# Re-slotting the transposes, projections and evictions of the FFN attention stream across the tensor, vector and scalar engines

A Trainium2 kernel in raw Bass for eight cores, reviewed for correctness before it was run.

## The reference

~~~python
import numpy as np
import jax
import jax.numpy as jnp
def _softmax(x, axis=-1):
    return jax.nn.softmax(x, axis=axis)
def _gelu(x):
    return jax.nn.gelu(x, approximate=True)
def _silu(x):
    return jax.nn.silu(x)
def _sigmoid(x):
    return jax.nn.sigmoid(x)
def _layernorm(x, axis=-1, eps=1e-5):
    m = jnp.mean(x, axis=axis, keepdims=True)
    v = jnp.var(x, axis=axis, keepdims=True)
    return (x - m) / jnp.sqrt(v + eps)
def _scatter_add(tgt, idx, src, axis=0):
    return tgt.at[idx].add(src)
def _segment_sum(src, seg, n):
    return jax.ops.segment_sum(src, seg, n)
kernel_name = 'mk_recurrent_d1_jaxref_1024_a44f46'
def setup_inputs(seed: int = 0):
    np.random.seed(seed)
    _w = jnp.asarray
    def _L0_attn_setup():
        import jax, jax.numpy as jnp
        import numpy as np
        B, S, D, H = (4, 2048, 1024, 16)
        HD = D // H
        LN_EPS = 1e-05
        KERN_EPS = 1e-06
        def kernel_func(q, k):
            scores = jnp.einsum('bhqd,bhkd->bhqk', q, k) / jnp.sqrt(jnp.asarray(HD, q.dtype))
            w = jax.nn.relu(scores)
            return w / (jnp.sum(w, axis=-1, keepdims=True) + KERN_EPS)
        key = jax.random.key(seed)
        k1, k2, k3 = jax.random.split(key, 3)
        scale = 1.0 / np.sqrt(D)
        return {'x': jax.random.normal(k1, (B, S, D), dtype=jnp.float32), 'w_qkv': jax.random.normal(k2, (D, 3 * D), dtype=jnp.float32) * scale, 'w_out': jax.random.normal(k3, (D, D), dtype=jnp.float32) * scale, 'b_out': jnp.zeros((D,), dtype=jnp.float32), 'gamma': jnp.ones((D,), dtype=jnp.float32), 'beta': jnp.zeros((D,), dtype=jnp.float32)}
    _L0_attn_in = _L0_attn_setup()
    def _L0_ffn_setup():
        import jax, jax.numpy as jnp
        import numpy as np
        DIM = 1024
        DEPTH = 2
        HEADS = 8
        DIM_HEAD = 64
        WINDOW = 512
        INNER = HEADS * DIM_HEAD
        HID = int(DIM * 4 * 2 / 3)
        B, N = (2, 8192)
        QK_SCALE = 8.0
        def shift_token(t):
            t1, t2 = jnp.split(t, 2, axis=-1)
            t2 = jnp.pad(t2, ((0, 0), (1, 0), (0, 0)))[:, :-1]
            return jnp.concatenate([t1, t2], axis=-1)
        def l2norm(t):
            return t / jnp.clip(jnp.linalg.norm(t, axis=-1, keepdims=True), 1e-12)
        def rotate_half(x):
            x1, x2 = jnp.split(x, 2, axis=-1)
            return jnp.concatenate([-x2, x1], axis=-1)
        def rotary_xpos(q, k):
            n = q.shape[-2]
            half_idx = jnp.arange(0, DIM_HEAD, 2, dtype=jnp.float32)
            inv_freq = 1.0 / 10000.0 ** (half_idx / DIM_HEAD)
            t = jnp.arange(n, dtype=jnp.float32)
            freqs = t[:, None] * inv_freq[None, :]
            freqs = jnp.concatenate([freqs, freqs], axis=-1)
            base = (half_idx + 0.4 * DIM_HEAD) / (1.4 * DIM_HEAD)
            power = (t - n // 2) / float(WINDOW // 2)
            scale = base[None, :] ** power[:, None]
            scale = jnp.concatenate([scale, scale], axis=-1)
            cos, sin = (jnp.cos(freqs), jnp.sin(freqs))
            q = q * cos * scale + rotate_half(q) * sin * scale
            k = k * cos / scale + rotate_half(k) * sin / scale
            return (q, k)
        def local_attention(q, k, v):
            b, h, n, d = q.shape
            w = n // WINDOW
            bq = q.reshape(b, h, w, WINDOW, d) * QK_SCALE
            bk = k.reshape(b, h, w, WINDOW, d)
            bv = v.reshape(b, h, w, WINDOW, d)
            def look_around(t):
                p = jnp.pad(t, ((0, 0), (0, 0), (1, 0), (0, 0), (0, 0)))
                return jnp.concatenate([p[:, :, :w], p[:, :, 1:]], axis=3)
            bk, bv = (look_around(bk), look_around(bv))
            bt = jnp.arange(n).reshape(w, WINDOW)
            btp = jnp.pad(bt, ((1, 0), (0, 0)), constant_values=-1)
            btk = jnp.concatenate([btp[:w], btp[1:]], axis=1)
            sim = jnp.einsum('bhwid,bhwjd->bhwij', bq, bk)
            i = bt[:, :, None]
            j = btk[:, None, :]
            mask = (i < j) | (i > j + WINDOW) | (j == -1)
            sim = jnp.where(mask, -jnp.finfo(sim.dtype).max, sim)
            attn = jax.nn.softmax(sim, axis=-1)
            out = jnp.einsum('bhwij,bhwjd->bhwid', attn, bv)
            return out.reshape(b, h, n, d)
        def _layer(x, wqkv, qs, ksc, wo, lg, lb, w1, b1, w2, b2):
            b, n, _ = x.shape
            h = shift_token(x)
            qkv = h @ wqkv
            q, k, v = jnp.split(qkv, 3, axis=-1)
            to_heads = lambda t: t.reshape(b, n, HEADS, DIM_HEAD).transpose(0, 2, 1, 3)
            q, k, v = (to_heads(q), to_heads(k), to_heads(v))
            q = l2norm(q) * qs
            k = l2norm(k) * ksc
            q, k = rotary_xpos(q, k)
            o = local_attention(q, k, v)
            o = o.transpose(0, 2, 1, 3).reshape(b, n, INNER)
            x = x + o @ wo
            h = shift_token(x)
            mu = h.mean(-1, keepdims=True)
            var = h.var(-1, keepdims=True)
            h = (h - mu) / jnp.sqrt(var + 1e-05) * lg + lb
            h = h @ w1 + b1
            a, g = jnp.split(h, 2, axis=-1)
            h = a * jax.nn.gelu(g, approximate=False)
            x = x + h @ w2 + b2
            return x
        key = jax.random.key(seed)
        ks = jax.random.split(key, 6)
        return {'x': jax.random.normal(ks[0], (B, N, DIM), jnp.float32), 'wqkv': jax.random.normal(ks[1], (DEPTH, DIM, 3 * INNER), jnp.float32) * 0.02, 'q_scale': jnp.ones((DEPTH, DIM_HEAD), jnp.float32), 'k_scale': jnp.ones((DEPTH, DIM_HEAD), jnp.float32), 'wo': jax.random.normal(ks[2], (DEPTH, INNER, DIM), jnp.float32) * 0.02, 'ln_g': jnp.ones((DEPTH, DIM), jnp.float32), 'ln_b': jnp.zeros((DEPTH, DIM), jnp.float32), 'w1': jax.random.normal(ks[3], (DEPTH, DIM, 2 * HID), jnp.float32) * 0.02, 'b1': jnp.zeros((DEPTH, 2 * HID), jnp.float32), 'w2': jax.random.normal(ks[4], (DEPTH, HID, DIM), jnp.float32) * 0.02, 'b2': jnp.zeros((DEPTH, DIM), jnp.float32)}
    _L0_ffn_in = _L0_ffn_setup()
    _d = {
        "L0_attn_x": _L0_attn_in["x"],
        "L0_attn_w_qkv": _L0_attn_in["w_qkv"],
        "L0_attn_w_out": _L0_attn_in["w_out"],
        "L0_attn_b_out": _L0_attn_in["b_out"],
        "L0_attn_gamma": _L0_attn_in["gamma"],
        "L0_attn_beta": _L0_attn_in["beta"],
        "L0_ffn_wqkv": _L0_ffn_in["wqkv"],
        "L0_ffn_q_scale": _L0_ffn_in["q_scale"],
        "L0_ffn_k_scale": _L0_ffn_in["k_scale"],
        "L0_ffn_wo": _L0_ffn_in["wo"],
        "L0_ffn_ln_g": _L0_ffn_in["ln_g"],
        "L0_ffn_ln_b": _L0_ffn_in["ln_b"],
        "L0_ffn_w1": _L0_ffn_in["w1"],
        "L0_ffn_b1": _L0_ffn_in["b1"],
        "L0_ffn_w2": _L0_ffn_in["w2"],
        "L0_ffn_b2": _L0_ffn_in["b2"],
    }
    _x0 = _d["L0_attn_x"]
    _d["L0_attn_x"] = jax.random.normal(jax.random.fold_in(jax.random.key(seed), 1), (8, 2048, 1024), dtype=_x0.dtype)
    del _x0
    return _d
def reference(L0_attn_x, L0_attn_w_qkv, L0_attn_w_out, L0_attn_b_out, L0_attn_gamma, L0_attn_beta, L0_ffn_wqkv, L0_ffn_q_scale, L0_ffn_k_scale, L0_ffn_wo, L0_ffn_ln_g, L0_ffn_ln_b, L0_ffn_w1, L0_ffn_b1, L0_ffn_w2, L0_ffn_b2):
    def _L0_attn_ref(x, w_qkv, w_out, b_out, gamma, beta):
        import jax, jax.numpy as jnp
        import numpy as np
        B, S, D, H = (4, 2048, 1024, 16)
        HD = D // H
        LN_EPS = 1e-05
        KERN_EPS = 1e-06
        def kernel_func(q, k):
            scores = jnp.einsum('bhqd,bhkd->bhqk', q, k) / jnp.sqrt(jnp.asarray(HD, q.dtype))
            w = jax.nn.relu(scores)
            return w / (jnp.sum(w, axis=-1, keepdims=True) + KERN_EPS)
        Bx, Sx, _ = x.shape
        qkv = (x @ w_qkv).reshape(Bx, Sx, H, 3 * HD)
        q, k, v = jnp.split(qkv, 3, axis=-1)
        q = q.transpose(0, 2, 1, 3)
        k = k.transpose(0, 2, 1, 3)
        v = v.transpose(0, 2, 1, 3)
        attn = kernel_func(q, k)
        out = jnp.einsum('bhqk,bhkd->bhqd', attn, v)
        out = out.transpose(0, 2, 1, 3).reshape(Bx, Sx, D)
        out = out @ w_out + b_out
        y = x + out
        mu = jnp.mean(y, axis=-1, keepdims=True)
        var = jnp.var(y, axis=-1, keepdims=True)
        return (y - mu) * jax.lax.rsqrt(var + LN_EPS) * gamma + beta
    def _L0_ffn_ref(x, wqkv, q_scale, k_scale, wo, ln_g, ln_b, w1, b1, w2, b2):
        import jax, jax.numpy as jnp
        import numpy as np
        DIM = 1024
        DEPTH = 2
        HEADS = 8
        DIM_HEAD = 64
        WINDOW = 512
        INNER = HEADS * DIM_HEAD
        HID = int(DIM * 4 * 2 / 3)
        B, N = (2, 8192)
        QK_SCALE = 8.0
        def shift_token(t):
            t1, t2 = jnp.split(t, 2, axis=-1)
            t2 = jnp.pad(t2, ((0, 0), (1, 0), (0, 0)))[:, :-1]
            return jnp.concatenate([t1, t2], axis=-1)
        def l2norm(t):
            return t / jnp.clip(jnp.linalg.norm(t, axis=-1, keepdims=True), 1e-12)
        def rotate_half(x):
            x1, x2 = jnp.split(x, 2, axis=-1)
            return jnp.concatenate([-x2, x1], axis=-1)
        def rotary_xpos(q, k):
            n = q.shape[-2]
            half_idx = jnp.arange(0, DIM_HEAD, 2, dtype=jnp.float32)
            inv_freq = 1.0 / 10000.0 ** (half_idx / DIM_HEAD)
            t = jnp.arange(n, dtype=jnp.float32)
            freqs = t[:, None] * inv_freq[None, :]
            freqs = jnp.concatenate([freqs, freqs], axis=-1)
            base = (half_idx + 0.4 * DIM_HEAD) / (1.4 * DIM_HEAD)
            power = (t - n // 2) / float(WINDOW // 2)
            scale = base[None, :] ** power[:, None]
            scale = jnp.concatenate([scale, scale], axis=-1)
            cos, sin = (jnp.cos(freqs), jnp.sin(freqs))
            q = q * cos * scale + rotate_half(q) * sin * scale
            k = k * cos / scale + rotate_half(k) * sin / scale
            return (q, k)
        def local_attention(q, k, v):
            b, h, n, d = q.shape
            w = n // WINDOW
            bq = q.reshape(b, h, w, WINDOW, d) * QK_SCALE
            bk = k.reshape(b, h, w, WINDOW, d)
            bv = v.reshape(b, h, w, WINDOW, d)
            def look_around(t):
                p = jnp.pad(t, ((0, 0), (0, 0), (1, 0), (0, 0), (0, 0)))
                return jnp.concatenate([p[:, :, :w], p[:, :, 1:]], axis=3)
            bk, bv = (look_around(bk), look_around(bv))
            bt = jnp.arange(n).reshape(w, WINDOW)
            btp = jnp.pad(bt, ((1, 0), (0, 0)), constant_values=-1)
            btk = jnp.concatenate([btp[:w], btp[1:]], axis=1)
            sim = jnp.einsum('bhwid,bhwjd->bhwij', bq, bk)
            i = bt[:, :, None]
            j = btk[:, None, :]
            mask = (i < j) | (i > j + WINDOW) | (j == -1)
            sim = jnp.where(mask, -jnp.finfo(sim.dtype).max, sim)
            attn = jax.nn.softmax(sim, axis=-1)
            out = jnp.einsum('bhwij,bhwjd->bhwid', attn, bv)
            return out.reshape(b, h, n, d)
        def _layer(x, wqkv, qs, ksc, wo, lg, lb, w1, b1, w2, b2):
            b, n, _ = x.shape
            h = shift_token(x)
            qkv = h @ wqkv
            q, k, v = jnp.split(qkv, 3, axis=-1)
            to_heads = lambda t: t.reshape(b, n, HEADS, DIM_HEAD).transpose(0, 2, 1, 3)
            q, k, v = (to_heads(q), to_heads(k), to_heads(v))
            q = l2norm(q) * qs
            k = l2norm(k) * ksc
            q, k = rotary_xpos(q, k)
            o = local_attention(q, k, v)
            o = o.transpose(0, 2, 1, 3).reshape(b, n, INNER)
            x = x + o @ wo
            h = shift_token(x)
            mu = h.mean(-1, keepdims=True)
            var = h.var(-1, keepdims=True)
            h = (h - mu) / jnp.sqrt(var + 1e-05) * lg + lb
            h = h @ w1 + b1
            a, g = jnp.split(h, 2, axis=-1)
            h = a * jax.nn.gelu(g, approximate=False)
            x = x + h @ w2 + b2
            return x
        for l in range(DEPTH):
            x = _layer(x, wqkv[l], q_scale[l], k_scale[l], wo[l], ln_g[l], ln_b[l], w1[l], b1[l], w2[l], b2[l])
        return x
    x = L0_attn_x
    xn = _layernorm(x, axis=-1)
    s = _L0_attn_ref(xn, L0_attn_w_qkv, L0_attn_w_out, L0_attn_b_out, L0_attn_gamma, L0_attn_beta)
    g = _silu(_L0_ffn_ref(xn, L0_ffn_wqkv, L0_ffn_q_scale, L0_ffn_k_scale, L0_ffn_wo, L0_ffn_ln_g, L0_ffn_ln_b, L0_ffn_w1, L0_ffn_b1, L0_ffn_w2, L0_ffn_b2))
    x = x + s * g
    return x
~~~

## The kernel before

This version passed the check below.

Parts that the change does not touch are left out, as marked.

~~~python
import numpy as np
import ml_dtypes
import concourse.bass as bass
import concourse.mybir as mybir
from concourse.bass_utils import run_bass_kernel_spmd
F32 = mybir.dt.float32
BF16 = mybir.dt.bfloat16
AF = mybir.ActivationFunctionType
ALU = mybir.AluOpType
AX = mybir.AxisListType
S = 2048
NT = 16
D = 1024
KT = 8
HA = 16
HF = 8
HD = 64
INNER = 512
HID = 2730
HID_T = 22
WIN = 512
NEG = -1.0e30
QK_SCALE = 8.0
LN_EPS = 1e-5
XRING = 5
# ... lines 26 to 33 left out
class Map:
# ... lines 35 to 40 left out
    def take(self, name, elems, dtype):
        size = (elems * (4 if dtype == F32 else 2) + 63) // 64 * 64
        for i, (off, have) in enumerate(self.room):
            if have >= size:
                self.room[i:i + 1] = [(off + size, have - size)] if have > size else []
                self.held[name] = (off, size)
                self.t[name] = self.nc.alloc_sbuf_tensor_at(name, [128, elems], dtype, offset=off)
                return self.t[name][:, :]
        raise MemoryError(f"{name}: {size}; {self.room}")
    def give(self, *names):
# ... lines 51 to 54 left out
        for off, size in self.room:
            if merged and merged[-1][0] + merged[-1][1] == off:
                merged[-1] = (merged[-1][0], merged[-1][1] + size)
            else:
                merged.append((off, size))
        self.room = merged
def host_constants():
    c = {}
    c["ident"] = np.eye(128, dtype=ml_dtypes.bfloat16)
    r = np.arange(128)[:, None]
    cc = np.arange(128)[None, :]
# ... lines 66 to 122 left out
SIGNALS = (
# ... lines 124 to 128 left out
    "z_in0", "z_in1", "z_in2", "z_in3", "wf_in", "wo_in", "tab_in", "tab_set", "lb_in",
    "zT_zero", "kz_zero", "sh_zero", "zb_set", "zt_mm", "zt_ev", "qk_mm", "v_mm", "v_ev", "sq_set", "ss_set",
    "rn_set", "qk_set", "t2_set", "c_set", "tok_set", "qt_mm", "qt_ev",
    "s_mm", "s5_mm", "m_set", "x_set", "t_mm", "e_set", "av_mm2", "on_set", "ot_mm", "ot_ev", "wo_mm", "d_set",
    "sh_in0", "sh_in1", "l_var", "l_rstd", "l_norm", "l_mul", "l_set", "ht_mm", "ht_ev",
    "b_in", "w1_in0", "w1_in1", "w1_in2", "w1_in3", "w2_in0", "w2_in1",
    "ag_mm", "gel_set", "h4_set", "w_mm", "w_ev", "w_zadd",
# ... lines 136 to 142 left out
def plan(nc):
# ... lines 144 to 158 left out
    for n, shp in ins.items():
        dr[n] = nc.dram_tensor(n, shp, F32, kind="ExternalInput").ap()
    dr["masks"] = nc.dram_tensor("masks", [128, 256], BF16, kind="ExternalInput").ap()
    dr["ident"] = nc.dram_tensor("ident", [128, 128], BF16, kind="ExternalInput").ap()
    dr["out"] = nc.dram_tensor("out", [S, D], F32, kind="ExternalOutput").ap()
    for n, w, dt in (("xn", D, F32), ("s", D, F32)):
        dr["scr_" + n] = nc.dram_tensor("scr_" + n, [S, w], dt, kind="Internal").ap()
    k.sem = {n: nc.semaphore(n).__enter__() for n in SIGNALS}
    k.ps = nc.alloc_psum_tensor("psum", [128, 4096], F32)[:, :]
    m = Map(nc)
    k.b = b = {}
    def take(name, elems, dt):
        b[name] = m.take(name, elems, dt)
    take("ident", 128, BF16)
    take("eps", 2, F32)
    take("xmv", 2 * NT, F32)
# ... lines 175 to 209 left out
    temps = (("kz", 2 * 4 * 6 * 128, BF16), ("vr", 7 * 512, BF16), ("qr", 2 * 512, BF16), ("lg", D, F32),
             ("lb", D, F32), ("zb", D, BF16), ("zT", 2 * KT * 129, BF16), ("qk", D, F32), ("sq", D, F32),
             ("tok", D, BF16), ("attn", 3 * 640, BF16), ("atT", 2 * 640, BF16), ("on", 512, BF16),
             ("oT", 512, BF16), ("sh", 2 * 512, F32), ("aw", 512, F32), ("h2b", D, BF16), ("masks", 256, BF16),
             ("qkg", 128, F32), ("qkgs", 128, F32), ("ss", 32, F32), ("nm", 4, F32), ("sums", 16, F32),
# ... lines 215 to 239 left out
def p0_sync(e, k):
    s, dr, b = k.sem, k.dr, k.b
    xr = three(b["xr"], XRING)
    for t in range(NT):
        if t == 1:
            e.dma_start(b["ident"][:, :], dr["ident"]).then_inc(s["const_in"], 16)
        if t >= XRING:
            e.wait_ge(s[f"xn_out{t % XRING}"], 16 * (t // XRING))
# ... lines 248 to 260 left out
def p0_tensor(e, k):
    s, b = k.sem, k.b
    xT, xb = three(b["xnT"], KT), three(b["xb"], 2)
    wv = three(b["w0"], KT)
    ident = b["ident"]
    def turn(t):
        if t >= 2:
            e.wait_ge(s["xT_ev"], t - 1)
        e.wait_ge(s["x_cast"], t + 1)
        tp = three(bank(k, 6 + t % 2).bitcast(BF16), KT)
        for kk in range(KT):
            ins = e.transpose(tp[:, kk, :], xb[:, t % 2, kk * 128:(kk + 1) * 128], ident)
        ins.then_inc(s["xT_mm"], 1)
    e.wait_ge(s["const_in"], 16)
    turn(0)
    turn(1)
    e.wait_ge(s["wv_in"], 16)
    for t in range(NT):
        e.wait_ge(s["xT_ev"], t + 1)
        if t >= 3:
            e.wait_ge(s["qkv_act"], t - 2)
        for kk in range(KT):
            for nch in range(2):
                ins = e.matmul(bank(k, 2 * (t % 3) + nch), xT[:, kk, t * 128:(t + 1) * 128],
                               wv[:, kk, nch * 512:(nch + 1) * 512], start=(kk == 0), stop=(kk == KT - 1))
        ins.then_inc(s["qkv_mm"], 1)
        if t + 2 < NT:
            turn(t + 2)
def p0_vector(e, k):
    s, b = k.sem, k.b
# ... lines 291 to 347 left out
def p1_tensor(e, k):
# ... lines 349 to 351 left out
    for g in range(16, 48):
        j, m, half = (g - 16) // 16, (g % 16) // 2, g % 2
        w = three(b[("w1", "w0")[j]], KT)
        if g == 16:
            e.wait_ge(s["wq_in"], 16)
        elif g == 32:
            e.wait_ge(s["wk_in"], 16)
        if g - 3 < 16:
            e.wait_ge(s["qkv_act"], g - 2)
        elif (g - 3) % 2 == 0:
            e.wait_ge(s["qkv_dve"], (g - 19) // 2 + 1)
        else:
            e.wait_ge(s["qkv_act"], 16 + (g - 19) // 2 + 1)
        for kk in range(KT):
            for nch in range(2):
                c = half * 1024 + nch * 512
                ins = e.matmul(bank(k, 2 * (g % 3) + nch), w[:, kk, m * 128:(m + 1) * 128],
                               xT[:, kk, c:c + 512], start=(kk == 0), stop=(kk == KT - 1))
        ins.then_inc(s["qkv_mm"], 1)
def p1_vector(e, k):
    s, b = k.sem, k.b
    qT, kT = three(b["qTa"], KT), three(b["kTa"], KT)
    for g in range(16, 48, 2):
        m = (g % 16) // 2
        e.wait_ge(s["qkv_mm"], g + 1)
        if g < 32:
            e.tensor_scalar(qT[:, m, 0:1024], bank(k, 2 * (g % 3), 2), 0.125, None,
                            ALU.mult).then_inc(s["qkv_dve"], 1)
        else:
            e.tensor_copy(kT[:, m, 0:1024], bank(k, 2 * (g % 3), 2)).then_inc(s["qkv_dve"], 1)
def p1_scalar(e, k):
    s, b = k.sem, k.b
    qT, kT = three(b["qTa"], KT), three(b["kTa"], KT)
    for g in range(17, 48, 2):
        m = (g % 16) // 2
        e.wait_ge(s["qkv_mm"], g + 1)
        if g < 32:
            e.activation(qT[:, m, 1024:2048], bank(k, 2 * (g % 3), 2), AF.Copy,
                         scale=0.125).then_inc(s["qkv_act"], 1)
        else:
            e.activation(kT[:, m, 1024:2048], bank(k, 2 * (g % 3), 2), AF.Copy).then_inc(s["qkv_act"], 1)
def proj_before(g):
    return max(0, (g - 7) // 2)
def ring_item(i):
    g = i // 16
    return 48 + i + (proj_before(g) if i % 16 >= 2 else proj_before(g - 1))
def ring_proj(n):
    g = 9 + 2 * n
    return 48 + 16 * g + 2 + n if g < 32 else 48 + 512 + n
def xn_stored(e, s):
    for t in range(XRING):
        e.wait_ge(s[f"xn_out{t}"], 16 * ((NT - t + XRING - 1) // XRING))
def p2_tensor(e, k):
# ... lines 405 to 411 left out
    def pair_free(r):
        if r - 3 < 48:
            if (r - 3) % 2 == 0:
                e.wait_ge(s["qkv_dve"], (r - 19) // 2 + 1)
            else:
                e.wait_ge(s["qkv_act"], 16 + (r - 19) // 2 + 1)
            return
        kind, n = holder[r - 3]
        if kind == "proj":
            e.wait_ge(s["y_ev"], n + 1)
        elif n % 2 == 0:
            e.wait_ge(s["ev_dve"], n // 2 + 1)
        else:
            e.wait_ge(s["ev_act"], n // 2 + 1)
    def scores(i):
# ... lines 427 to 434 left out
    def weigh(i):
        g, t = i // 16, i % 16
        if i % 2 == 0:
            e.wait_ge(s["ev_dve"], i // 2 + 1)
        else:
            e.wait_ge(s["ev_act"], i // 2 + 1)
        if t == 0 and g >= 1:
# ... lines 442 to 447 left out
    def project(n):
        pair = 2 * (ring_proj(n) % 3)
        pair_free(ring_proj(n))
        e.wait_ge(s["o_set"], 16 * (n // 4 + 1))
        for kk in range(KT):
            for nch in range(2):
                ins = e.matmul(bank(k, pair + nch), qT[:, kk, tile_rows(n)], wo[:, kk, nch * 512:(nch + 1) * 512],
                               start=(kk == 0), stop=(kk == KT - 1))
        ins.then_inc(s["y_mm"], 1)
    e.wait_ge(s["ones_set"], 1)
# ... lines 458 to 576 left out
def p2_gpsimd(e, k):
# ... lines 578 to 599 left out
    for g in range(32):
# ... lines 601 to 613 left out
        if g >= 8 and g % 2 == 0:
            y_norm((g - 8) // 2)
        ahead = (1 if g % 2 else 0) if g < 28 else (1, 2, 2, 0)[g - 28]
        for n in range(biased, biased + (ahead if g >= 7 else 0)):
            y_bias(n)
            biased = n + 1
# ... lines 620 to 626 left out
    e.wait_ge(s["qkv_mm"], 48)
    for n in ("gamma_a", "beta_a", "bout_a"):
        e.dma_start(b[n][:, :], dr[n].broadcast_to([128, D])).then_inc(s["gb_in"], 16)
    xn_stored(e, s)
    def load(n):
        e.dma_start(b[f"yx{n % 6}"], dr["scr_xn"][tile_rows(n), :]).then_inc(s[f"xc_in{n % 6}"], 16)
    def store(n):
        e.wait_ge(s["s_set"], n + 1)
        e.dma_start(dr["scr_s"][tile_rows(n), :], b[f"yx{n % 6}"]).then_inc(s[f"s_out{n % 6}"], 16)
    for n in range(6):
        load(n)
    for n in range(12):
        store(n)
        if n + 6 < NT:
            e.wait_ge(s[f"s_out{n % 6}"], 16 * (n // 6 + 1))
            load(n + 6)
    e.wait_ge(s["av_mm"], 512)
    load_constants(e, k, 0)
    e.wait_ge(s["o_set"], 64)
    load_z(e, k, range(4))
    for n in range(12, NT):
        store(n)
STEPS = range(-3, NT + 4)
def is_tile(t):
    return 0 <= t < NT
def span(a):
    return min(a, 4) + 1
def stream_free(e, k, l):
    if l == 0:
        e.wait_ge(k.sem["av_mm"], 512)
    else:
        e.wait_ge(k.sem["w_zadd"], NT * l)
def score_bank(u):
    return 3 + 2 * (u % 2)
def turned(k, u):
    return bank(k, score_bank(u), 2).bitcast(BF16)[:, 1280:1920]
def t_tensor(e, k, l):
    s, b = k.sem, k.b
    T0, U0 = NT * l, 128 * l
    ident = b["ident"]
    zb, tok, on, h2b = three(b["zb"], KT), three(b["tok"], KT), three(b["on"], 4), three(b["h2b"], KT)
    zT = b["zT"].rearrange("p (b k c) -> p b k c", b=2, k=KT)
    wf, wo = three(b["wf"], KT), three(b["wo"], 4)
    qr = b["qr"].rearrange("p (b g c) -> p b g c", b=2, g=4)
    kz = b["kz"].rearrange("p (r g s c) -> p r g s c", r=2, g=4, s=6)
    vr = three(b["vr"], 7)
    attn, atT, oT = three(b["attn"], 3), three(b["atT"], 2), three(b["oT"], 4)
    masks = three(b["masks"], 2)
    wide = bank(k, 0, 2)
    turn = three(bank(k, 2).bitcast(BF16), KT)
    def z_turn(t, part):
        if part == 0:
            e.wait_ge(s["zb_set"], T0 + t + 1)
            if t >= 4:
                e.wait_ge(s["ot_ev"], T0 + t - 3)
            elif t >= 2:
                e.wait_ge(s["qt_ev"], T0 + t - 1)
            elif t == 1:
                e.wait_ge(s["v_ev"], T0 + 1)
        for kk in range(4 * part, 4 * part + 4):
            ins = e.transpose(turn[:, kk, :], zb[:, kk, :], ident)
        if part:
            ins.then_inc(s["zt_mm"], 1)
    def project(t, j, out, part):
        for kk in range(4 * part, 4 * part + 4):
            lo = 1 if kk < 4 else 0
            ins = e.matmul(out, zT[:, t % 2, kk, lo:lo + 128], wf[:, kk, j * 512:(j + 1) * 512],
                           start=(kk == 0), stop=(kk == KT - 1))
        return ins
    def v(t, part):
        if part == 0:
            if t == 0:
                e.wait_ge(s["wf_in"], 16 * (l + 1))
            e.wait_ge(s["zt_ev"], T0 + t + 1)
            if t >= 6:
                e.wait_ge(s["ht_ev"], T0 + t - 5)
        ins = project(t, 2, bank(k, 2), part)
        if part:
            ins.then_inc(s["v_mm"], 1)
    def qk(t, j, part):
        if j == 0 and part == 0:
            e.wait_ge(s["zt_ev"], T0 + t + 1)
            if t >= 1:
                e.wait_ge(s["qk_set"], T0 + t)
            if t >= 4:
                e.wait_ge(s["d_set"], T0 + t - 3)
        ins = project(t, j, wide[:, j * 512:(j + 1) * 512], part)
        if part:
            ins.then_inc(s["qk_mm"], 1)
    def qk_turn(t, part):
        if part == 0:
            e.wait_ge(s["tok_set"], T0 + t + 1)
            if t + 1 < NT:
                e.wait_ge(s["v_ev"], T0 + t + 2)
            else:
                e.wait_ge(s["ht_ev"], T0 + t - 4)
        for kk in range(4 * part, 4 * part + 4):
            ins = e.transpose(turn[:, kk, :], tok[:, kk, :], ident)
        if part:
            ins.then_inc(s["qt_mm"], 1)
    def o_turn(t, part):
        if part == 0:
            e.wait_ge(s["on_set"], T0 + t + 1)
            if t + 2 < NT:
                e.wait_ge(s["qt_ev"], T0 + t + 3)
            else:
                e.wait_ge(s["ht_ev"], T0 + t - 2)
            for g in range(4):
                ins = e.transpose(turn[:, g, :], on[:, g, :], ident)
            ins.then_inc(s["ot_mm"], 1)
    def out_project(t, part):
        if part == 0:
            if t == 0:
                e.wait_ge(s["wo_in"], 16 * (l + 1))
            e.wait_ge(s["ot_ev"], T0 + t + 1)
            if t + 3 < NT:
                e.wait_ge(s["qk_set"], T0 + t + 4)
            else:
                e.wait_ge(s["d_set"], T0 + t)
        for g in range(4):
            ins = e.matmul(wide[:, part * 512:(part + 1) * 512], oT[:, g, :], wo[:, g, part * 512:(part + 1) * 512],
                           start=(g == 0), stop=(g == 3))
        if part:
            ins.then_inc(s["wo_mm"], 1)
    def h_turn(t, part):
        if part == 0:
            e.wait_ge(s["l_set"], T0 + t + 1)
            if t + 6 < NT:
                e.wait_ge(s["zt_ev"], T0 + t + 7)
            elif t + 2 < NT:
                e.wait_ge(s["ot_ev"], T0 + t + 3)
            else:
                e.wait_ge(s["ht_ev"], T0 + t)
        for kk in range(4 * part, 4 * part + 4):
            ins = e.transpose(turn[:, kk, :], h2b[:, kk, :], ident)
        if part:
            ins.then_inc(s["ht_mm"], 1)
    def side(a, h, part):
        if h == 0 and is_tile(a + 2):
            v(a + 2, part)
        elif h in (1, 2) and is_tile(a + 2):
            qk(a + 2, h - 1, part)
        elif h == 3 and is_tile(a + 1):
            qk_turn(a + 1, part)
        elif h == 4 and is_tile(a - 1):
            o_turn(a - 1, part)
        elif h == 5 and is_tile(a + 3):
            z_turn(a + 3, part)
        elif h == 6 and is_tile(a - 1):
            out_project(a - 1, part)
        elif h == 7 and is_tile(a - 3):
            h_turn(a - 3, part)
    def keys(u, j, m, stop):
        a, h = u // 8, u % 8
        slot = (a - span(a) + 1 + j) % 6
        return e.matmul(bank(k, score_bank(u), 2)[:, j * 128:(j + m) * 128], qr[:, a % 2, h // 2, :],
                        kz[:, h % 2, h // 2, slot:slot + m, :], start=True, stop=stop)
    def mask(u, j, which):
        return e.matmul(bank(k, score_bank(u), 2)[:, j * 128:(j + 1) * 128], ident, masks[:, which, :],
                        start=False, stop=True)
    def scores(u):
        a, h = u // 8, u % 8
        n = span(a)
        if h == 0:
            e.wait_ge(s["qt_ev"], T0 + a + 1)
        if u >= 2:
            e.wait_ge(s["x_set"], U0 + u - 1)
        if n == 5:
            keys(u, 0, 1, False)
            mask(u, 0, 0)
            first, last = 1, 4
        else:
            keys(u, n - 1, 1, False)
            ins = mask(u, n - 1, 1)
            first, last = 0, n - 1
        while first < last:
            m = min(last - first, 6 - (a - n + 1 + first) % 6)
            ins = keys(u, first, m, True)
            first += m
        ins.then_inc(s["s_mm"], 1)
    def own_scores(u):
        if span(u // 8) == 5:
            if u >= 2:
                e.wait_ge(s["e_set"], U0 + u - 1)
            keys(u, 4, 1, False)
            mask(u, 4, 1).then_inc(s["s5_mm"], 1)
    def weight_turn(u):
        e.wait_ge(s["x_set"], U0 + u + 1)
        if u >= 2:
            e.wait_ge(s["e_set"], U0 + u - 1)
        for j in range(span(u // 8)):
            ins = e.transpose(turned(k, u)[:, tile_rows(j)], attn[:, u % 3, tile_rows(j)], ident)
        ins.then_inc(s["t_mm"], 1)
    def weigh(u):
        a, h = u // 8, u % 8
        n = span(a)
        e.wait_ge(s["e_set"], U0 + u + 1)
        if h == 0:
            e.wait_ge(s["v_ev"], T0 + a + 1)
            if a >= 1:
                e.wait_ge(s["on_set"], T0 + a)
        for j in range(n):
            ins = e.matmul(bank(k, 7)[:, h * 64:(h + 1) * 64], atT[:, u % 2, tile_rows(j)],
                           vr[:, (a - n + 1 + j) % 7, h * 64:(h + 1) * 64], start=(j == 0), stop=(j == n - 1))
        ins.then_inc(s["av_mm2"], 1)
    stream_free(e, k, l)
    if l == 0:
        e.wait_ge(s["ua_set"], 32)
        e.wait_ge(s["ub_set"], 32)
        e.wait_ge(s["y_ev"], NT)
    e.wait_ge(s["kz_zero"], l + 1)
    for a in STEPS:
        if a == 0:
            scores(0)
            scores(1)
        for h in range(8):
            u = 8 * a + h
            if is_tile(a):
                weight_turn(u)
                if u + 2 < 128:
                    scores(u + 2)
            if 1 <= u <= 128 and (is_tile(a) or h == 0):
                weigh(u - 1)
            side(a, h, 0)
            if is_tile(a) and u + 2 < 128:
                own_scores(u + 2)
            side(a, h, 1)
def t_vector(e, k, l, own):
    s, b = k.sem, k.b
    T0, U0 = NT * l, 128 * l
    atT, nm, sums = three(b["atT"], 2), b["nm"], three(b["sums"], 2)
    rs, on = b["rs"], b["on"]
    zt, sh, aw = three(b["z"], NT), three(b["sh"], 2), b["aw"]
    lbn = b["lbn"].rearrange("p (b c d) -> p b c d", b=2, c=2)
    lmv = three(b["lmv"], 2)
    qk, sq, ss = b["qk"], b["sq"], three(b["ss"], 2)
    ts = b["ts"].rearrange("p (t j o r d) -> p t j o r d", t=NT, j=2, o=1, r=2)
    wide = bank(k, 0, 2)
    def evict(u):
        w = span(u // 8) * 128
        e.wait_ge(s["t_mm"], U0 + u + 1)
        if u >= 2:
            e.wait_ge(s["av_mm2"], U0 + u - 1)
        e.tensor_copy(atT[:, u % 2, 0:w], turned(k, u)[:, 0:w]).then_inc(s["e_set"], 1)
    def top(u):
        w = span(u // 8) * 128
        e.wait_ge(s["s_mm"], U0 + u + 1)
        if span(u // 8) == 5:
            e.wait_ge(s["s5_mm"], 96 * l + u - 31)
        e.tensor_reduce(nm[:, u % 4:u % 4 + 1], bank(k, score_bank(u), 2)[:, 0:w], axis=AX.X, op=ALU.max,
                        negate=True).then_inc(s["m_set"], 1)
    def o_norm(t):
        e.wait_ge(s["av_mm2"], U0 + 8 * (t + 1))
        if t >= 1:
            e.wait_ge(s["on_set"], T0 + t)
        own.mark(e.reciprocal(rs, sums[:, t % 2, :]))
        own.settle()
        if t >= 1:
            e.wait_ge(s["ot_mm"], T0 + t)
        e.tensor_tensor(on.rearrange("p (h d) -> p h d", h=8), bank(k, 7).rearrange("p (h d) -> p h d", h=8),
                        rs.rearrange("p (h o) -> p h o", o=1).broadcast_to([128, 8, HD]),
                        ALU.mult).then_inc(s["on_set"], 1)
    def l_stats(t):
        e.wait_ge(s[f"sh_in{t % 2}"], sh_count(l, t))
        if t >= 2:
            e.wait_ge(s["l_norm"], 2 * (T0 + t - 1))
        own.mark(e.bn_stats(lbn[:, t % 2, 0, :], zt[:, t, 0:512]))
        own.mark(e.bn_stats(lbn[:, t % 2, 1, :], sh[:, t % 2, :]))
        own.settle()
        e.bn_aggr(lmv[:, t % 2, 0:2], lbn[:, t % 2, :, :].rearrange("p c d -> p (c d)")).then_inc(s["l_var"], 1)
    def l_norm(t):
        e.wait_ge(s["l_rstd"], T0 + t + 1)
        if t >= 1:
            e.wait_ge(s["l_set"], T0 + t)
        mu, r = lmv[:, t % 2, 0:1], lmv[:, t % 2, 2:3]
        e.tensor_scalar(aw, zt[:, t, 0:512], mu, r, ALU.subtract, ALU.mult).then_inc(s["l_norm"], 1)
        e.tensor_scalar(sh[:, t % 2, :], sh[:, t % 2, :], mu, r, ALU.subtract, ALU.mult).then_inc(s["l_norm"], 1)
    def squares(t):
        e.wait_ge(s["sq_set"], T0 + t + 1)
        own.mark(e.reduce_sum(ss[:, 0, :], sq.rearrange("p (h d) -> p h d", h=16), axis=AX.X))
        own.settle()
        e.tensor_scalar(ss[:, 0, :], ss[:, 0, :], 1e-24, None, ALU.max).then_inc(s["ss_set"], 1)
    def qk_norm(t):
        e.wait_ge(s["rn_set"], T0 + t + 1)
        if t >= 1:
            e.wait_ge(s["tok_set"], T0 + t)
        e.tensor_tensor(qk.rearrange("p (h d) -> p h d", h=16), wide.rearrange("p (h d) -> p h d", h=16),
                        ss[:, 1, :].rearrange("p (h o) -> p h o", o=1).broadcast_to([128, 16, HD]),
                        ALU.mult).then_inc(s["qk_set"], 1)
    def sines(t):
        e.wait_ge(s["tab_set"], 2 * (l + 1))
        e.wait_ge(s["qk_set"], T0 + t + 1)
        q5 = qk.rearrange("p (j h r d) -> p j h r d", j=2, h=8, r=2)
        s5 = sq.rearrange("p (j h r d) -> p j h r d", j=2, h=8, r=2)
        for j in range(2):
            for r in range(2):
                e.tensor_tensor(s5[:, j, :, r, :], q5[:, j, :, 1 - r, :],
                                ts[:, t, j, :, r, :].broadcast_to([128, 8, 32]), ALU.mult).then_inc(s["t2_set"], 1)
    def residual(t):
        e.wait_ge(s["wo_mm"], T0 + t + 1)
        e.tensor_tensor(zt[:, t, :], zt[:, t, :], wide, ALU.add).then_inc(s["d_set"], 1)
    stream_free(e, k, l)
    for a in STEPS:
        if a == 0:
            top(0)
            top(1)
        for h in range(8):
            u = 8 * a + h
            if is_tile(a):
                evict(u)
            if h == 0 and is_tile(a - 1):
                o_norm(a - 1)
            elif h == 1 and is_tile(a - 3):
                l_stats(a - 3)
            elif h == 3 and is_tile(a - 3):
                l_norm(a - 3)
            elif h == 4 and is_tile(a + 2):
                squares(a + 2)
            elif h == 5 and is_tile(a + 2):
                qk_norm(a + 2)
            elif h == 6 and is_tile(a + 2):
                sines(a + 2)
            elif h == 7 and is_tile(a - 1):
                residual(a - 1)
            if is_tile(a) and u + 2 < 128:
                top(u + 2)
def sh_count(l, t):
    return 32 * (8 * l + t // 2 + 1) - (16 * (l + 1) if t % 2 == 0 else 0)
def t_scalar(e, k, l, own):
    s, b = k.sem, k.b
    T0, U0 = NT * l, 128 * l
    attn, nm, sums = three(b["attn"], 3), b["nm"], three(b["sums"], 2)
    sq, ss, lmv = b["sq"], three(b["ss"], 2), three(b["lmv"], 2)
    zT = b["zT"].rearrange("p (b k c) -> p b k c", b=2, k=KT)
    kz = b["kz"].rearrange("p (r g s c) -> p r g s c", r=2, g=4, s=6)
    qr = b["qr"].rearrange("p (b g c) -> p b g c", b=2, g=4)
    vr, oT, h2T = three(b["vr"], 7), three(b["oT"], 4), three(b["h2T"], KT)
    turn = three(bank(k, 2).bitcast(BF16), KT)
    def weights(u):
        a, h = u // 8, u % 8
        w = span(a) * 128
        e.wait_ge(s["m_set"], U0 + u + 1)
        if u >= 3:
            e.wait_ge(s["t_mm"], U0 + u - 2)
        e.activation(attn[:, u % 3, 0:w], bank(k, score_bank(u), 2)[:, 0:w], AF.Exp, bias=nm[:, u % 4:u % 4 + 1],
                     accum_out=sums[:, a % 2, h:h + 1]).then_inc(s["x_set"], 1)
    def h_evict(t):
        e.wait_ge(s["ht_mm"], T0 + t + 1)
        e.activation(h2T[:, :, tile_rows(t)], turn, AF.Copy).then_inc(s["ht_ev"], 1)
    def square(t):
        e.wait_ge(s["qk_mm"], 2 * (T0 + t + 1))
        if t >= 1:
            e.wait_ge(s["tok_set"], T0 + t)
        e.activation(sq, bank(k, 0, 2), AF.Square).then_inc(s["sq_set"], 1)
    def l_rstd(t):
        e.wait_ge(s["l_var"], T0 + t + 1)
        own.mark(e.activation(lmv[:, t % 2, 2:3], lmv[:, t % 2, 1:2], AF.Ln, bias=b["eps"][:, 0:1]))
        own.settle()
        e.activation(lmv[:, t % 2, 2:3], lmv[:, t % 2, 2:3], AF.Exp, scale=-0.5).then_inc(s["l_rstd"], 1)
    def v_evict(t):
        e.wait_ge(s["v_mm"], T0 + t + 1)
        e.activation(vr[:, t % 7, :], bank(k, 2), AF.Copy).then_inc(s["v_ev"], 1)
    def r_norm(t):
        e.wait_ge(s["ss_set"], T0 + t + 1)
        if t >= 1:
            e.wait_ge(s["qk_set"], T0 + t)
        own.mark(e.activation(ss[:, 1, :], ss[:, 0, :], AF.Ln))
        own.settle()
        e.activation(ss[:, 1, :], ss[:, 1, :], AF.Exp, scale=-0.5).then_inc(s["rn_set"], 1)
    def o_evict(t):
        e.wait_ge(s["ot_mm"], T0 + t + 1)
        if t >= 1:
            e.wait_ge(s["wo_mm"], T0 + t)
        e.activation(oT, turn[:, 0:4, :], AF.Copy).then_inc(s["ot_ev"], 1)
    def qk_evict(t):
        e.wait_ge(s["kz_zero"], l + 1)
        e.wait_ge(s["qt_mm"], T0 + t + 1)
        e.activation(qr[:, t % 2, :, :], turn[:, 0:4, :], AF.Copy)
        e.activation(kz[0:64, 0, :, t % 6, :], turn[0:64, 4:8, :], AF.Copy)
        e.activation(kz[64:128, 1, :, t % 6, :], turn[64:128, 4:8, :], AF.Copy).then_inc(s["qt_ev"], 1)
    def z_evict(t):
        e.wait_ge(s["zt_mm"], T0 + t + 1)
        if t == 0:
            e.wait_ge(s["zT_zero"], l + 1)
        e.activation(zT[:, (t + 1) % 2, 4:8, 0:1], turn[:, 4:8, 127:128], AF.Copy)
        e.activation(zT[:, t % 2, :, 1:129], turn, AF.Copy).then_inc(s["zt_ev"], 1)
    stream_free(e, k, l)
    for a in STEPS:
        if a == 0:
            weights(0)
            weights(1)
        for h in range(8):
            u = 8 * a + h
            if h == 0 and is_tile(a - 4):
                h_evict(a - 4)
            elif h == 1 and is_tile(a + 2):
                v_evict(a + 2)
            elif h == 2 and is_tile(a - 3):
                l_rstd(a - 3)
            elif h == 3 and is_tile(a + 2):
                square(a + 2)
            elif h == 4 and is_tile(a + 1):
                qk_evict(a + 1)
            elif h == 5:
                if is_tile(a - 1):
                    o_evict(a - 1)
                if is_tile(a + 2):
                    r_norm(a + 2)
            elif h == 6 and is_tile(a + 3):
                z_evict(a + 3)
            if is_tile(a) and u + 2 < 128:
                weights(u + 2)
def t_gpsimd(e, k, l):
    s, b, dr = k.sem, k.b, k.dr
    T0 = NT * l
    zt, sh, aw, h2b = three(b["z"], NT), three(b["sh"], 2), b["aw"], b["h2b"]
    zT = b["zT"].rearrange("p (b k c) -> p b k c", b=2, k=KT)
    tc, ts = b["tc"].rearrange("p (t c) -> p t c", t=NT), b["ts"].rearrange("p (t c) -> p t c", t=NT)
    qk, sq, tok = b["qk"], b["sq"], b["tok"]
    lg, lb = b["lg"], b["lb"]
    def cast(t):
        if l == 0:
            e.wait_ge(s[f"z_in{t % 4}"], 16 * (t // 4 + 1))
        if t >= 1:
            e.wait_ge(s["zt_mm"], T0 + t)
        e.tensor_copy(b["zb"], zt[:, t, :]).then_inc(s["zb_set"], 1)
    def scale_shift(t):
        if t == 0:
            e.wait_ge(s["lb_in"], 16 * (l + 1))
        e.wait_ge(s["l_norm"], 2 * (T0 + t + 1))
        for j, x in ((0, aw), (1, sh[:, t % 2, :])):
            e.tensor_tensor(x, x, lg[:, j * 512:(j + 1) * 512], ALU.mult).then_inc(s["l_mul"], 1)
        if t >= 1:
            e.wait_ge(s["ht_mm"], T0 + t)
        for j, x in ((0, aw), (1, sh[:, t % 2, :])):
            e.wait_ge(s["l_mul"], 2 * (T0 + t) + j + 1)
            ins = e.tensor_tensor(h2b[:, j * 512:(j + 1) * 512], x, lb[:, j * 512:(j + 1) * 512], ALU.add)
        ins.then_inc(s["l_set"], 1)
    def rotate(t):
        e.wait_ge(s["t2_set"], 4 * (T0 + t + 1))
        q4 = qk.rearrange("p (j h d) -> p j h d", j=2, h=8)
        for j in range(2):
            c = tc[:, t, j * 64:(j + 1) * 64].rearrange("p (o d) -> p o d", o=1).broadcast_to([128, 8, HD])
            e.tensor_tensor(q4[:, j, :, :], q4[:, j, :, :], c, ALU.mult).then_inc(s["c_set"], 1)
        e.wait_ge(s["c_set"], 2 * (T0 + t + 1))
        if t >= 1:
            e.wait_ge(s["qt_mm"], T0 + t)
        e.tensor_tensor(tok, qk, sq, ALU.add).then_inc(s["tok_set"], 1)
    stream_free(e, k, l)
    e.memset(b["kz"], 0.0).then_inc(s["kz_zero"], 1)
    e.memset(zT[:, 0, 4:8, 0:1], 0.0).then_inc(s["zT_zero"], 1)
    e.memset(sh[0:1, 0, :], 0.0).then_inc(s["sh_zero"], 1)
    e.wait_ge(s["sh_zero"], l + 1)
    for a in STEPS:
        if is_tile(a + 3):
            cast(a + 3)
        if a == -3:
            e.wait_ge(s["tab_in"], 16 * 6 * (l + 1))
            for x, g in ((tc, b["qkg"]), (ts, b["qkgs"])):
                e.tensor_tensor(x, x, g.rearrange("p (o c) -> p o c", o=1).broadcast_to([128, NT, 128]),
                                ALU.mult).then_inc(s["tab_set"], 1)
# ... lines 1088 to 1102 left out
def t_sync(e, k, l):
# ... lines 1104 to 1106 left out
    if l == 1:
        stream_free(e, k, l)
        load_constants(e, k, l)
    else:
        for n in range(4):
            e.wait_ge(s[f"s_out{n}"], 48)
        e.wait_ge(s["y_mm"], NT)
        load_z(e, k, range(4, NT))
    for t in range(NT):
        p = t % 2
        if t >= 2:
            e.wait_ge(s["l_set"], T0 + t - 1)
        e.wait_ge(s["d_set"], T0 + t + 1)
        if t == 0:
            e.wait_ge(s["sh_zero"], l + 1)
        else:
            e.dma_start(sh[0:1, p, :], zt[127:128, t - 1, 512:1024]).then_inc(s[f"sh_in{p}"], 16)
        e.dma_start(sh[1:128, p, :], zt[0:127, t, 512:1024]).then_inc(s[f"sh_in{p}"], 16)
# ... lines 1125 to 1139 left out
def m_sync(e, k, l):
    s, dr, b = k.sem, k.dr, k.b
    e.wait_ge(s["ht_ev"], NT * (l + 1))
    e.dma_start(b["b1a"], dr[f"b1a_f{l}"]).then_inc(s["b_in"], 16)
    e.dma_start(b["b1g"], dr[f"b1g_f{l}"]).then_inc(s["b_in"], 16)
# ... lines 1145 to 1148 left out
def m_rows(kt):
    return 128 if kt < HID_T - 1 else HID - 128 * (HID_T - 1)
def m_gpsimd(e, k, l):
    s, dr, b = k.sem, k.dr, k.b
    w1 = b["w1b"].rearrange("p (g k c) -> p g k c", g=4, k=KT)
    w2 = three(b["w2b"], 11)
    zt, tmp = three(b["z"], NT), b["tmp2"]
    e.wait_ge(s["ht_ev"], NT * (l + 1))
    for half in range(2):
        q = 2 * l + half
        for kt in range(HID_T):
            rows = m_rows(kt)
            for ag in range(2):
                n = 2 * (HID_T * half + kt) + ag
                slot = n % 4
                if n >= 4:
                    e.wait_ge(s["ag_mm"], 88 * l + n - 3)
                e.dma_start(w1[:, slot, :, 0:rows],
                            dr[("w1a_f", "w1g_f")[ag] + str(l)][:, kt * 128:kt * 128 + rows].rearrange(
                                "(k p) c -> p k c", p=128)).then_inc(s[f"w1_in{slot}"], 16)
        for kh in range(2):
            if half or kh:
# ... lines 1171 to 1180 left out
def m_tensor(e, k, l):
    s, b = k.sem, k.b
    w1 = b["w1b"].rearrange("p (g k c) -> p g k c", g=4, k=KT)
    w2, h2T, h4 = three(b["w2b"], 11), three(b["h2T"], KT), three(b["h4"], HID_T)
    e.wait_ge(s["ht_ev"], NT * (l + 1))
    e.wait_ge(s["d_set"], NT * (l + 1))
    for half in range(2):
        q = 2 * l + half
        for kt in range(HID_T):
            rows = m_rows(kt)
            for ag in range(2):
                n = 2 * (HID_T * half + kt) + ag
                e.wait_ge(s[f"w1_in{n % 4}"], 16 * (22 * l + n // 4 + 1))
                if kt >= 2:
                    e.wait_ge(s["gel_set" if ag else "h4_set"], HID_T * q + kt - 1)
                elif half:
                    e.wait_ge(s["w_ev"], 16 * q)
                pair = bank(k, 4 * ag + 2 * (kt % 2), 2)
                for kk in range(KT):
                    for nch in range(2):
                        ins = e.matmul(pair[0:rows, nch * 512:(nch + 1) * 512], w1[:, n % 4, kk, 0:rows],
                                       h2T[:, kk, half * 1024 + nch * 512:half * 1024 + (nch + 1) * 512],
                                       start=(kk == 0), stop=(kk == KT - 1))
                ins.then_inc(s["ag_mm"], 1)
        e.wait_ge(s["h4_set"], HID_T * (q + 1))
# ... lines 1206 to 1231 left out
def m_vector(e, k, l, own):
# ... lines 1233 to 1236 left out
    for half in range(2):
# ... lines 1238 to 1246 left out
        for kh in range(2):
            for ti in range(8):
# ... lines 1249 to 1251 left out
                if kh == 0:
                    e.tensor_tensor(zt[:, t, :], zt[:, t, :], pair, ALU.add).then_inc(s["w_ev"], 1)
                else:
                    if ti or half:
                        e.wait_ge(s["w_zadd"], 8 * q + ti)
# ... lines 1257 to 1355 left out
~~~

## The change

The attention stream of the two FFN layers interleaves eight head slots per token tile with projection, transpose and output work for neighbouring tiles. This version places that side work at half-slot granularity ("0A" to "7B"). Each transpose group is issued whole, the attention-output transpose comes before the q/k transpose, and the second q/k projection half and the output projection are spread over two heads. The evictions from PSUM bank 2 follow the same order on the scalar engine, and the residual add moves to the first slot of the next step. The waits that hand bank 2 from one user to the next are rewritten to match.

~~~diff
--- before.py
+++ after.py
@@ -673,21 +673,17 @@
     attn, atT, oT = three(b["attn"], 3), three(b["atT"], 2), three(b["oT"], 4)
     masks = three(b["masks"], 2)
     wide = bank(k, 0, 2)
     turn = three(bank(k, 2).bitcast(BF16), KT)
-    def z_turn(t, part):
-        if part == 0:
-            e.wait_ge(s["zb_set"], T0 + t + 1)
-            if t >= 4:
-                e.wait_ge(s["ot_ev"], T0 + t - 3)
-            elif t >= 2:
-                e.wait_ge(s["qt_ev"], T0 + t - 1)
-            elif t == 1:
-                e.wait_ge(s["v_ev"], T0 + 1)
-        for kk in range(4 * part, 4 * part + 4):
+    def z_turn(t):
+        e.wait_ge(s["zb_set"], T0 + t + 1)
+        if t >= 2:
+            e.wait_ge(s["qt_ev"], T0 + t - 1)
+        elif t == 1:
+            e.wait_ge(s["v_ev"], T0 + 1)
+        for kk in range(KT):
             ins = e.transpose(turn[:, kk, :], zb[:, kk, :], ident)
-        if part:
-            ins.then_inc(s["zt_mm"], 1)
+        ins.then_inc(s["zt_mm"], 1)
     def project(t, j, out, part):
         for kk in range(4 * part, 4 * part + 4):
             lo = 1 if kk < 4 else 0
             ins = e.matmul(out, zT[:, t % 2, kk, lo:lo + 128], wf[:, kk, j * 512:(j + 1) * 512],
@@ -712,29 +708,26 @@
                 e.wait_ge(s["d_set"], T0 + t - 3)
         ins = project(t, j, wide[:, j * 512:(j + 1) * 512], part)
         if part:
             ins.then_inc(s["qk_mm"], 1)
-    def qk_turn(t, part):
-        if part == 0:
-            e.wait_ge(s["tok_set"], T0 + t + 1)
-            if t + 1 < NT:
-                e.wait_ge(s["v_ev"], T0 + t + 2)
-            else:
-                e.wait_ge(s["ht_ev"], T0 + t - 4)
-        for kk in range(4 * part, 4 * part + 4):
+    def o_turn(t):
+        e.wait_ge(s["on_set"], T0 + t + 1)
+        if t + 3 < NT:
+            e.wait_ge(s["v_ev"], T0 + t + 4)
+        else:
+            e.wait_ge(s["ht_ev"], T0 + t - 2)
+        for g in range(4):
+            ins = e.transpose(turn[:, g, :], on[:, g, :], ident)
+        ins.then_inc(s["ot_mm"], 1)
+    def qk_turn(t):
+        e.wait_ge(s["tok_set"], T0 + t + 1)
+        if t >= 2:
+            e.wait_ge(s["ot_ev"], T0 + t - 1)
+        else:
+            e.wait_ge(s["v_ev"], T0 + t + 2)
+        for kk in range(KT):
             ins = e.transpose(turn[:, kk, :], tok[:, kk, :], ident)
-        if part:
-            ins.then_inc(s["qt_mm"], 1)
-    def o_turn(t, part):
-        if part == 0:
-            e.wait_ge(s["on_set"], T0 + t + 1)
-            if t + 2 < NT:
-                e.wait_ge(s["qt_ev"], T0 + t + 3)
-            else:
-                e.wait_ge(s["ht_ev"], T0 + t - 2)
-            for g in range(4):
-                ins = e.transpose(turn[:, g, :], on[:, g, :], ident)
-            ins.then_inc(s["ot_mm"], 1)
+        ins.then_inc(s["qt_mm"], 1)
     def out_project(t, part):
         if part == 0:
             if t == 0:
                 e.wait_ge(s["wo_in"], 16 * (l + 1))
@@ -747,36 +740,39 @@
             ins = e.matmul(wide[:, part * 512:(part + 1) * 512], oT[:, g, :], wo[:, g, part * 512:(part + 1) * 512],
                            start=(g == 0), stop=(g == 3))
         if part:
             ins.then_inc(s["wo_mm"], 1)
-    def h_turn(t, part):
-        if part == 0:
-            e.wait_ge(s["l_set"], T0 + t + 1)
-            if t + 6 < NT:
-                e.wait_ge(s["zt_ev"], T0 + t + 7)
-            elif t + 2 < NT:
-                e.wait_ge(s["ot_ev"], T0 + t + 3)
-            else:
-                e.wait_ge(s["ht_ev"], T0 + t)
-        for kk in range(4 * part, 4 * part + 4):
+    def h_turn(t):
+        e.wait_ge(s["l_set"], T0 + t + 1)
+        if t + 6 < NT:
+            e.wait_ge(s["zt_ev"], T0 + t + 7)
+        elif t + 4 < NT:
+            e.wait_ge(s["qt_ev"], T0 + t + 5)
+        elif t + 2 < NT:
+            e.wait_ge(s["ot_ev"], T0 + t + 3)
+        else:
+            e.wait_ge(s["ht_ev"], T0 + t)
+        for kk in range(KT):
             ins = e.transpose(turn[:, kk, :], h2b[:, kk, :], ident)
-        if part:
-            ins.then_inc(s["ht_mm"], 1)
-    def side(a, h, part):
-        if h == 0 and is_tile(a + 2):
-            v(a + 2, part)
-        elif h in (1, 2) and is_tile(a + 2):
-            qk(a + 2, h - 1, part)
-        elif h == 3 and is_tile(a + 1):
-            qk_turn(a + 1, part)
-        elif h == 4 and is_tile(a - 1):
-            o_turn(a - 1, part)
-        elif h == 5 and is_tile(a + 3):
-            z_turn(a + 3, part)
-        elif h == 6 and is_tile(a - 1):
-            out_project(a - 1, part)
-        elif h == 7 and is_tile(a - 3):
-            h_turn(a - 3, part)
+        ins.then_inc(s["ht_mm"], 1)
+    def side(a, slot):
+        if is_tile(a + 2):
+            if slot in ("0A", "0B"):
+                v(a + 2, int(slot == "0B"))
+            elif slot in ("1A", "1B"):
+                qk(a + 2, 0, int(slot == "1B"))
+            elif slot in ("2B", "3A"):
+                qk(a + 2, 1, int(slot == "3A"))
+        if slot == "2A" and is_tile(a - 1):
+            o_turn(a - 1)
+        elif slot == "4A" and is_tile(a + 1):
+            qk_turn(a + 1)
+        elif slot == "6A" and is_tile(a + 3):
+            z_turn(a + 3)
+        elif slot in ("6B", "7B") and is_tile(a - 1):
+            out_project(a - 1, int(slot == "7B"))
+        elif slot == "7A" and is_tile(a - 3):
+            h_turn(a - 3)
     def keys(u, j, m, stop):
         a, h = u // 8, u % 8
         slot = (a - span(a) + 1 + j) % 6
         return e.matmul(bank(k, score_bank(u), 2)[:, j * 128:(j + m) * 128], qr[:, a % 2, h // 2, :],
@@ -846,12 +842,12 @@
                 if u + 2 < 128:
                     scores(u + 2)
             if 1 <= u <= 128 and (is_tile(a) or h == 0):
                 weigh(u - 1)
-            side(a, h, 0)
+            side(a, f"{h}A")
             if is_tile(a) and u + 2 < 128:
                 own_scores(u + 2)
-            side(a, h, 1)
+            side(a, f"{h}B")
 def t_vector(e, k, l, own):
     s, b = k.sem, k.b
     T0, U0 = NT * l, 128 * l
     atT, nm, sums = three(b["atT"], 2), b["nm"], three(b["sums"], 2)
@@ -933,10 +929,13 @@
         for h in range(8):
             u = 8 * a + h
             if is_tile(a):
                 evict(u)
-            if h == 0 and is_tile(a - 1):
-                o_norm(a - 1)
+            if h == 0:
+                if is_tile(a - 2):
+                    residual(a - 2)
+                if is_tile(a - 1):
+                    o_norm(a - 1)
             elif h == 1 and is_tile(a - 3):
                 l_stats(a - 3)
             elif h == 3 and is_tile(a - 3):
                 l_norm(a - 3)
@@ -945,10 +944,8 @@
             elif h == 5 and is_tile(a + 2):
                 qk_norm(a + 2)
             elif h == 6 and is_tile(a + 2):
                 sines(a + 2)
-            elif h == 7 and is_tile(a - 1):
-                residual(a - 1)
             if is_tile(a) and u + 2 < 128:
                 top(u + 2)
 def sh_count(l, t):
     return 32 * (8 * l + t // 2 + 1) - (16 * (l + 1) if t % 2 == 0 else 0)
@@ -1016,25 +1013,25 @@
             weights(0)
             weights(1)
         for h in range(8):
             u = 8 * a + h
-            if h == 0 and is_tile(a - 4):
-                h_evict(a - 4)
-            elif h == 1 and is_tile(a + 2):
+            if h == 1 and is_tile(a + 2):
                 v_evict(a + 2)
-            elif h == 2 and is_tile(a - 3):
-                l_rstd(a - 3)
+            elif h == 2:
+                if is_tile(a - 1):
+                    o_evict(a - 1)
+                if is_tile(a - 3):
+                    l_rstd(a - 3)
             elif h == 3 and is_tile(a + 2):
                 square(a + 2)
             elif h == 4 and is_tile(a + 1):
                 qk_evict(a + 1)
-            elif h == 5:
-                if is_tile(a - 1):
-                    o_evict(a - 1)
-                if is_tile(a + 2):
-                    r_norm(a + 2)
+            elif h == 5 and is_tile(a + 2):
+                r_norm(a + 2)
             elif h == 6 and is_tile(a + 3):
                 z_evict(a + 3)
+            elif h == 7 and is_tile(a - 3):
+                h_evict(a - 3)
             if is_tile(a) and u + 2 < 128:
                 weights(u + 2)
 def t_gpsimd(e, k, l):
     s, b, dr = k.sem, k.b, k.dr
~~~

## The check

The check is the build for the chip, then a run in the instruction-level simulator with its race detector on. The run must end, and the outputs must be finite and agree with the reference within bounds. The ways it can end:

A. it passes
B. a data race: two accesses to the same memory (SBUF, PSUM or DRAM) that nothing orders, a PSUM bank conflict among them
C. a semaphore race: a wait that different increments can meet, or an increment or clear that is not ordered with a wait and can change what the wait sees
D. deadlock or hang: instructions wait on each other for ever, whether the build finds the cycle, the simulator stops, or the run times out
E. NaN or inf turns up in an output or on the way
F. wrong values: finite, but they differ from the reference by more than the check allows
G. a read of memory that was never written or still holds another tile's data, or an access out of bounds
H. the build refuses the kernel: no space, an operand or instruction that the hardware rules do not allow, or a check of the builder such as low-precision accumulation
I. the chip stops the program with an error

## The review, before the run

**PSUM bank 2 (highest risk).** Its users within step a are now v(a+2) at 0A/0B, o_turn(a-1) at 2A, qk_turn(a+1) at 4A, z_turn(a+3) at 6A and h_turn(a-3) at 7A. The scalar engine drains them in the same order at h = 1, 2, 4, 6, 7. Each wait must name the actual predecessor.

- `o_turn(t)` follows v(t+3): `v_ev, T0 + t + 4`. For t = 13..15 there is no v or z_turn, so the predecessor is h_turn(t-3): `ht_ev, T0 + t - 2`. Correct.
- `qk_turn(t)` follows o_turn(t-2): `ot_ev, T0 + t - 1`. For t = 0, 1 it follows v(t+1): `v_ev, T0 + t + 2`. Correct.
- `z_turn(t)` follows qk_turn(t-2): `qt_ev, T0 + t - 1`. For t = 1 it follows v(0): `v_ev, T0 + 1`. Correct.
- `h_turn(t)`: t ≤ 9 follows z_turn(t+6), t = 10, 11 follows qk_turn(t+4), t = 12, 13 follows o_turn(t+2), and t = 14, 15 follows h_turn(t-1). All four branches carry the right count.
- `v(t)` follows z_turn(t) for t < 6 and h_turn(t-6) afterwards. `ht_ev, T0 + t - 5` is exact.

**Banks 0 and 1.** qk(a+2) at 1A to 3A follows out_project(a-2) from step a-1. `d_set, T0 + t - 3` with t = a+2 is residual(a-2), which the vector engine now runs at h = 0 of step a.
- out_project(a-1) at 6B waits for qk_norm(a+2). In the tail it waits for residual(t-1), now at h = 0 of the same step.
- qk j=1 is accumulated at 2B and 3A. Only banks 2 to 7 are written between, so no start flag clears bank 1's bits; the Trainium skill's PSUM page confines that clear to one bank and the written quadrants.
- `square` waits for both halves through `qk_mm, 2 * (T0 + t + 1)`. There are still two increments per tile.

**Deadlock.** In slot (a,h) the tensor engine's front part needs scalar weights from h-2 and `evict` from h-1. `own_scores` needs only `evict` of h, which precedes the vector side work.
- S(a,2) o_evict needs T(a,2A), which needs V(a,0) and S(a,1).
- S(a,4) needs T(a,4A), which needs S(a,2) and `rotate(a+1)` from the previous step.
- T(a,6B) needs V(a,5), which needs S(a,5) and V(a,4), then S(a,3) and T(a,3A).
- S(a,7) h_evict needs T(a,7A), which needs scale_shift(a-3), at the latest after V(a,6). It does not need `weights(8a+9)`, issued after h_evict.
- V(a,0) residual(a-2) needs T(a-1,7B). Every arrow points backwards.

**Tail.** residual(15) runs at a = 17, l_stats(15) and h_evict(15) at a = 18, inside `STEPS`, which ends at 19. Each semaphore still gets 16 × (its per-tile count) per layer, so layer 1's T0 offsets and the MLP entry waits on `ht_ev` and `d_set` hold.

**SBUF reuse.**
- `oT`: o_evict waits for `wo_mm` of t-1.
- `on`: o_norm waits for `ot_mm`.
- `tok`, `zb`, `h2b`: producers wait for `qt_mm`, `zt_mm`, `ht_mm`, now raised by the last of all eight transposes.
- `zT`: z_evict(a+3) overwrites column 0 of the slot read by project(a+2). Its last read is at 3A, before z_turn at 6A, and `zt_mm` orders it.
- `kz`/`qr`: qk_evict(a+1) is later than before. Slot (a-5)%6 was last read in step a-1.
- `vr`: v still follows weigh(8a-1) in tensor order.
- `z`: l_stats(t) reads what residual(t) wrote, ordered by `d_set` → shift DMA → `sh_in`.
- `sums`: top(8a) still comes after o_norm(a-2) on the vector engine.

**Startup.** At a = -1, qk_turn(0) has `tok_set` and v(1). At a = 0, `scores(0)` waits for qk_evict(0), done at (-1, 4). At a = 1, o_turn(0) waits for v(3), issued in slot 0.

Shapes, dtypes and arithmetic are unchanged.

**Least trusted.** The fallback branches of `h_turn` and `o_turn` for the last tiles, together with the unseen order of `rotate` and `scale_shift` on gpsimd. Either order works.

A 93%, B 2.5%, C 0.5%, D 2%, E 0.3%, F 1%, G 0.4%, H 0.2%, I 0.1%.

Forecast: A.

## The result

The version passed the check. It also gave the right result on a Trainium2 chip.

## Why

The main risk is one shared place. PSUM bank 2 now takes, within a step a, `v(a+2)`, `o_turn(a-1)`, `qk_turn(a+1)`, `z_turn(a+3)` and `h_turn(a-3)`. The scalar engine drains them at h = 1, 2, 4, 6 and 7. The version holds because both orders changed together and each wait names the user directly before it.

**o_turn before qk_turn.**
- At "2A" with t = a-1, `e.wait_ge(s["v_ev"], T0 + t + 4)` asks for `v_evict(a+2)`, the previous user.
- The old count, `qt_ev` at T0 + t + 3, would ask for `qk_evict(a+1)`. In tensor order `o_turn` at "2A" now stands before `qk_turn(a+1)` at "4A". The tensor engine would wait at "2A" for an eviction that needs its own later transpose. That is a deadlock (not run).

**o_evict moved with it.**
- `qk_turn` waits on `ot_ev` at T0 + t - 1, which is `o_evict(a-1)`.
- Had `o_evict` stayed at h = 5, it would stand behind `qk_evict(a+1)` at h = 4 in scalar order. The tensor engine at "4A" would wait for `o_evict`. The scalar engine would wait at h = 4 for `qt_mm` from "4A" (not run).

**The last tiles.**
- `h_turn(t)` needs four cases: z_turn(t+6) up to t = 9, qk_turn(t+4) for 10 and 11, o_turn(t+2) for 12 and 13, and h_turn(t-1) for 14 and 15. The code has exactly these.
- The `qt_ev` branch is new, since `o_turn` no longer comes last of the two.
- Without it, `ot_ev` would name too early a user. In those steps `weight_turn(8a+7)` also waits for `weights(8a+7)`, which the scalar engine issues after `qk_evict`, so the slip might have stayed hidden. The runs do not settle this.

**Next tile's scores.** `scores(8a+8)` is issued at h = 6 of step a and waits for `qt_ev` at T0 + a + 2. That comes from `qk_evict(a+1)` at h = 4, which needs "4A". The transpose moved one head later and still comes before its reader.

**Banks 0 and 1.**
- `qk(a+2)` follows `out_project(a-2)`, and `d_set` at T0 + t - 3 is exactly `residual(a-2)`, now at h = 0 of step a.
- `out_project(a-1)` at "6B" waits for `qk_norm(a+2)`. In the tail it waits for `residual(a-2)`.
- The j = 1 projection stays open from "2B" to "3A". Only banks 3 to 7 are written between. A start flag clears bits only in its own bank and quadrants, as the Trainium skill's PSUM page has it, so the partial sum survives.

**zT and the whole transposes.** `z_evict(a+3)` overwrites column 0 of the slot that `project(a+2)` reads. The last read is at "3A", before `z_turn(a+3)` at "6A" raises `zt_mm`.

**Ends and counts.** `residual(15)` falls at a = 17 and `h_evict(15)` at a = 18, and `STEPS` runs to 19. `ht_ev` and `d_set` therefore reach `NT * (l + 1)`, which `m_tensor` waits for.

The runs show that the whole version passes. They do not show which waits are needed alone and which are covered by another. The gpsimd order of `rotate` and `scale_shift` is in lines left out.

## On a chip

The check counts a PSUM bank conflict among its data races, and the version passed it; the Trainium skill's PSUM page says that two engines meeting in one bank and quadrant raise an error and can corrupt data rather than stall. Here the chip run gave the right result, which covers the timing of that run, and the waits in the code carry the rest.

## The review in hindsight

The forecast was right. The step that decided it was the bank 2 walk: for each transpose and for `v` it named the actual predecessor and compared the count, with the tail branches taken tile by tile. The deadlock walk then placed `o_evict`, `qk_evict` and `residual` slot by slot.

Two small loose ends remain. "Only banks 2 to 7 are written between" is too wide: `o_turn` at "2A" comes before "2B", so between "2B" and "3A" only banks 3 to 7 are written. The conclusion stands.

The startup line checks `scores(0)` against `qk_evict(0)`, but the steady case is not worked out. `qk_turn` moved a head closer to `scores(8a+8)` at h = 6, and the `qt_ev` wait with `qk_evict` at h = 4 would have closed it in one line.

## What to carry to other kernels

When users of one PSUM bank are put in a new order, list them in the new order and check that each wait names the one directly before it, with separate lists for the first and last tiles. Move the evictions on the reading engine in the same way: an old wait can turn into a wait for something later in the same engine's stream. When an accumulation is split over other work, check that nothing between its parts starts a group or writes a transpose in the same bank and quadrant.
